# A change to a kernel

A Trainium2 kernel in raw Bass. Each change is traced through the code before it is run; then its result is given, and at the end why.

## The inputs

The reference program's inputs, by name, type and shape:

~~~text
L0_attn_a_x: float32 [8, 512, 128]
L0_attn_a_Wq: float32 [128, 128]
L0_attn_a_bq: float32 [128]
L0_attn_a_Wk: float32 [128, 128]
L0_attn_a_bk: float32 [128]
L0_attn_a_Wv: float32 [128, 128]
L0_attn_a_bv: float32 [128]
L0_attn_a_Wr: float32 [128, 512]
L0_attn_a_br: float32 [512]
L0_attn_a_Wo: float32 [128, 128]
L0_attn_a_bo: float32 [128]
L0_attn_b_W_qkv: float32 [768, 128]
L0_attn_b_W_proj: float32 [128, 256]
L0_attn_b_lambda_q1: float32 [8]
L0_attn_b_lambda_q2: float32 [8]
L0_attn_b_lambda_k1: float32 [8]
L0_attn_b_lambda_k2: float32 [8]
L0_ffn_Wg: float32 [128, 8]
L0_ffn_bg: float32 [8]
L0_ffn_W1: float32 [8, 128, 512]
L0_ffn_b1: float32 [8, 512]
L0_ffn_W2: float32 [8, 512, 128]
L0_ffn_b2: float32 [8, 128]
~~~

## The kernel

This version passes the check below. Parts that the changes do not touch are left out, as marked.

~~~python
from contextlib import ExitStack
import numpy as np
import concourse.bass as bass
from concourse import mybir
F32 = mybir.dt.float32
F16 = mybir.dt.float16
BF16 = mybir.dt.bfloat16
I32 = mybir.dt.int32
U32 = mybir.dt.uint32
ALU = mybir.AluOpType
ACT = mybir.ActivationFunctionType
AX = mybir.AxisListType.X
B = 8
S = 512
D = 128
T = B * S
NE = 8
FH = 512
FT = 4 * 7 + NE - 1
REG = 7 * S + 128
ROWW = 259
EPS = 1e-5
WEW = FH + 4 * D + D
BIAS = {"bv": (0, 128), "bo": (128, 128), "bg": (256, 8)}
BIASW = 3
NA, NBT = 6, 4
HLN = 6
DIRECT = 4
DIRECTS = 16 * 12
NB = 2 * B
NG = 4 * B + 8 * B
SCALE_A = float(1.0 / np.sqrt(40.0))
SCALE_B = float(8 ** -0.5)
SEGS = [(0, 3), (3, 8), (8, 14), (14, 16)]
NS = len(SEGS)
BLOCKS = [(k, t) for k, (lo, hi) in enumerate(SEGS) for t in range(4 * (hi - lo) + NE - 1)]
TAIL = [m for m, (k, t) in enumerate(BLOCKS) if k == NS - 1]
NM = len(BLOCKS)
M0 = TAIL[0]
OB = 0
RB = [1, 2, 3, 4, 5, 6, 7]
MOST = {"lead": 6, "score": 3, "smax": 4, "other": 3}
def first_of(b):
    return 4 * b if b < B else 4 * B + 8 * (b - B)
def batch_of(g):
    return g // 4 if g < 4 * B else B + (g - 4 * B) // 8
def end_of(b):
    return first_of(b + 1) - 1
def seg_of(b):
    return [k for k, (lo, hi) in enumerate(SEGS) if lo <= b < hi][0]
def closes(b):
    return b + 1 == SEGS[seg_of(b)][1]
def n_blocks(k):
    n = 4 * (SEGS[k][1] - SEGS[k][0]) + NE - 1
    return n - NE if k == NS - 1 else n
def tiles_of(b):
    n0 = NA * b if b < B else NA * B + NBT * (b - B)
    return range(n0, n0 + (NA if b < B else NBT))
def half_of_pair(g):
    return g < 4 * B and g % 2 == 0
def out_count(g):
    return (g + 1) // 2 if g < 4 * B else 2 * B + g - 4 * B + 1
def needs(g):
    gl, n0 = g - first_of(batch_of(g)), tiles_of(batch_of(g))[0]
    return (n0, n0 + 1, n0 + 2 + gl) if batch_of(g) < B else (n0 + gl // 4, n0 + 2 + gl // 4)
def v_count(b):
    return b + 1 if b < B else B + 2 * (b - B) + 2
def second_half(g):
    return g >= 4 * B and (g - 4 * B) % 8 >= 4
def added(g):
    return 0 if g < 4 * B else 4 * ((g - 4 * B) // 8) + max(0, (g - 4 * B) % 8 - 3)
def copied(sl):
    return DIRECTS if sl else 0
def first_column(n):
    return (n - 1 if n < 3 else n) if n < NA else n % NA
def put_count(n):
    return 48 * (n // HLN)
def quick0(b):
    return b < 2 or b == B
def quick1(b):
    return closes(b)
def tp_count(g):
    return copied(g % 4) + (32 * (g // 4) if g < 4 * B else 32 * (B - 1) + 16 * ((g - 4 * B) // 4 + 1))
AT_COUNT = [b + 1 if b < B else B + 2 * (b - B) + 2 for b in range(NB)]
GD = 17
RTN = 20
def weight_slot(m):
    if m < M0:
        return m % 7
    return f"t{m - M0}" if m < M0 + 5 else (m - 5) % 7
def weight_count(m):
    return 16 * sum(1 for o in range(m + 1) if weight_slot(o) == weight_slot(m))
def weight_before(m):
    old = [o for o in range(m) if weight_slot(o) == weight_slot(m)]
    return old[-1] if old else None
def x_sem(m):
    return (f"ldx{m % 6}", 16 * (m // 6 + 1)) if m < M0 else (f"ldxt{BLOCKS[m][1] % NE}", 16 * (BLOCKS[m][1] // NE + 1))
# ... lines 98 to 104 stand in the diff
    t, n = BLOCKS[m][1], n_blocks(NS - 1)
    return (f"sot{t}", 16) if t < n else ("sot", 16 * NE)
def ends_of_segment(k):
    ms = [m for m in range(NM) if BLOCKS[m][0] == k]
    return ms if k == NS - 1 else ms[-6:]
STAGES = {
    "smax": ("tensor", 0.216), "score": ("tensor", 0.216), "pv": ("tensor", 0.88), "mrow": ("tensor", 0.11), "oturn": ("tensor", 0.44),
    "hturn": ("tensor", 0.44), "feat": ("tensor", 0.86), "vproj": ("tensor", 1.1), "aturn": ("tensor", 0.44), "oproj": ("tensor", 1.1), "gturn": ("tensor", 0.44), "glogit": ("tensor", 0.92),
    "gplace": ("tensor", 0.21), "xturn": ("tensor", 0.11), "up": ("tensor", 0.89), "down": ("tensor", 0.89),
    "lead": ("tensor", 0.86), "lead_hi": ("scalar", 0.69), "lead_lo": ("vector", 0.75), "warm": ("tensor", 0.43),
    "rowmax": ("vector", 1.13), "normal": ("vector", 0.74), "join": ("gpsimd", 0.73), "split": ("gpsimd", 1.85), "ln_stats": ("vector", 1.3),
    "ln_apply": ("gpsimd", 3.14), "ln_apply_q": ("vector", 1.45), "columns": ("vector", 3.0),
    "resid": ("vector", 0.605),
    "gate_max": ("vector", 0.5), "gate_pick": ("vector", 0.3), "gate_slot": ("vector", 0.42), "route": ("vector", 0.47),
    "xcopy": ("scalar", 0.26), "plus_b2": ("vector", 0.35), "silu_b": ("vector", 0.605), "combine": ("vector", 0.27),
    "lambda_sums": ("vector", 0.5), "lambdas": ("vector", 0.3), "bias_parts": ("vector", 0.5),
    "expo": ("scalar", 0.49), "mcopy": ("scalar", 0.18), "ocopy": ("scalar", 0.49), "hcopy": ("scalar", 0.49), "raw": ("scalar", 0.5), "fhi": ("scalar", 0.585),
    "vcopy": ("scalar", 0.58), "b_hi": ("scalar", 1.05), "acopy": ("scalar", 0.49), "gcopy": ("scalar", 0.49),
    "gate_exp": ("scalar", 0.25), "silu_z": ("scalar", 0.48), "weigh": ("scalar", 0.265), "plus_p": ("gpsimd", 0.46), "mix": ("vector", 1.4), "wsum": ("tensor", 0.86), "silu_t": ("scalar", 0.49), "lambda_exp": ("scalar", 0.25),
    "index": ("gpsimd", 0.2), "ln_rstd": ("gpsimd", 1.36), "turned": ("gpsimd", 7.4), "silu_p": ("gpsimd", 2.64), "b_lo": ("gpsimd", 2.27), "scatter": ("gpsimd", 4.9), "send": ("gpsimd", 1.2),
    "xload": ("sync", 0.6), "setup": ("sync", 0.6), "put": ("sync", 1.8), "direct": ("sync", 3.6), "stack": ("sync", 1.2), "mput": ("sync", 0.6), "weights": ("sync", 1.1),
    "rows": ("sync", 1.1), "blank": ("sync", 0.6), "fill": ("sync", 9.0), "weights_b": ("sync", 0.6), "weights_p": ("sync", 0.6),
    "wload": ("sync", 1.0), "wstore": ("sync", 0.6),
}
TURN = 0.097
HOP = {"tensor": 0.21, "vector": 0.13, "scalar": 0.14, "gpsimd": 0.15, "sync": 0.05}
LANDS = {"direct": 2.5, "xload": 4.0, "setup": 3.0, "put": 5.5, "stack": 3.2, "mput": 2.0, "weights": 5.0, "rows": 4.2, "blank": 6.0, "weights_b": 4.0,
         "weights_p": 3.0, "wload": 14.0, "wstore": 8.0, "scatter": 4.0, "fill": 5.0, "send": 4.0}
FROM = [(19.77, 0.35), (33.0, 0.5), (82.0, 0.5), (100.00, 0.10)]
WEIGHT = {"tensor": 0.08, "vector": 0.0, "scalar": 0.0, "gpsimd": 0.0, "sync": 0.0}
def lands(stage, index, hop):
    if stage == "stack" and index[0] < 4 * B:
        return 7.0
    if stage == "put" and index[0] >= NA * B:
        return 2.6
    return LANDS.get(stage, hop)
MAIN = ("smax", "rowmax", "score", "expo", "pv")
ENGINES = ("tensor", "vector", "scalar", "gpsimd", "sync")
def schedule(ticks=False):
    clock = {"tensor": 0.0, "vector": 3.5, "scalar": 3.0, "gpsimd": 5.0, "sync": 1.8}
    order = {e: [] for e in ENGINES}
    ended, ring, marks = {}, {}, []
    rows_free, shape = [0.0] * 4, ["whole"]
    idle = {bank: 0.0 for bank in RB}
    holder = {bank: None for bank in RB}
    asked, blocked = {e: [] for e in ENGINES}, {}
    def after(*events):
        yield ("after", events)
    def do(rank, stage, *index, us=None, engine=None):
        yield from behind(stage, index)
        yield ("do", rank, stage, index, 0, us, engine)
    def fill_bank(rank, stage, *index, us=None):
        yield from behind(stage, index)
        yield ("do", rank, stage, index, 1, us, None)
    def fill_pair(rank, stage, *index):
        yield ("do", rank, stage, index, 2 if index[-1] % 4 < 3 else 1, None, None)
    def free_banks(n):
        best = None
        for bank in idle:
            if all(bank + i in idle for i in range(n)):
                parts = sum(1 for o in (bank - 1, bank + n) if o in idle)
                key = (max(idle[bank + i] for i in range(n)), parts, bank)
                if best is None or key < best:
                    best = key
        return best and (best[0], best[2], n)
    def find_banks(n, t, stage):
        kind = stage if stage in MOST else "other"
        held = sum(1 for bank in RB if bank not in idle and (holder[bank][0] if holder[bank][0] in MOST else "other") == kind)
        most = len(RB) if ("scored", (NG - 1,)) in ended else MOST[kind]
        if held >= most:
            return None
        pair, single = free_banks(2) if n == 2 and held + 2 <= most else None, free_banks(1)
        if single is None:
            return None
        if n == 2 and held > 1 and kind == "smax":
            return pair
        return pair if pair and pair[0] <= max(t, single[0]) else single
    def shape_of(stage, index):
        if stage in ("smax", "score") and index[0] >= 4 * B:
            return "rows"
# ... lines 185 to 189 left out
    def behind(stage, index):
        if stage in ("silu_b", "plus_b2", "silu_p", "silu_z", "combine", "weigh", "plus_p"):
            before = [m for m in range(index[0]) if on_pool(m) == on_pool(index[0])]
# ... lines 193 to 310 left out
    def setups():
        yield from do(-9, "bias_parts")
        ranks = (-9, -5, -4.9, -4.5, -4, -4, -1, 8, 8, 12)
        for i, n in enumerate((1, 4, 1, 1, 1, 1, 5, NS, 4, 2)):
# ... lines 315 to 432 left out
    def batch_ends():
        for b in range(NB):
# ... lines 435 to 468 left out
            if seg_of(b) == NS - 1:
# ... lines 470 to 479 left out
    def scattered(b, rank):
        yield from do(rank, "scatter", b)
        if closes(b) and seg_of(b) < NS - 1:
            yield from after(("route", (seg_of(b), 0)))
            yield from do(rank, "fill", seg_of(b))
    def rank_of(m):
        k, i = BLOCKS[m]
        return FROM[k][0] + FROM[k][1] * i
    def fetch_weights(ms):
        for m in ms:
            k, i = BLOCKS[m]
            rank = rank_of(m) - 1
            if k == NS - 1 and i < 5:
                rank = 60
                yield from after(("scored", (4 * B - 1,)))
            if k < NS - 1 or i >= NE:
                yield from after(("route", (k, 6)))
            yield from after(("wstore", (NE - 1,)))
            if weight_before(m) is not None:
                yield from after(("down", (weight_before(m),)))
            if k < NS - 1 and i > 2:
                yield ("behind", ("rows", (m - 3,)))
            yield from do(rank, "weights", m)
    def fetch_rows(ms):
        for m in ms:
            k, i = BLOCKS[m]
# ... lines 506 to 508 left out
            if k == NS - 1:
# ... lines 510 to 516 left out
            if k < NS - 1 or i >= NE:
                yield from after(("route", (k, 7)))
            yield from do(rank, "rows", m, us=0.46 if k == NS - 1 and i < NE else 1.1)
# ... lines 520 to 526 left out
    def expert(m):
        rank, tail = rank_of(m), BLOCKS[m][0] == NS - 1
        first, back_z = (M0, 6) if tail else (0, 2)
        if late(m):
# ... lines 531 to 545 left out
        if on_pool(m):
# ... lines 547 to 554 left out
        if on_pool(m):
# ... lines 556 to 663 left out
def build(nc, a):
    with ExitStack() as ctx:
# ... lines 666 to 720 left out
        WE = sb("WE", [128, 7, WEW], F32)
# ... lines 722 to 724 left out
        xs = [nc.dram_tensor(f"xs{i}", [NE * REG + 128, ROWW], F32, kind="Internal").ap() for i in range(NS)]
# ... lines 726 to 740 left out
            def wait_ge(self, name, value):
                if self.past.get(name, 0) < value:
                    self.eng.wait_ge(sem(name), value)
                    self.past[name] = value
# ... lines 745 to 751 left out
        def nth(m):
            return sum(1 for o in range(m + 1) if on_pool(o) == on_pool(m))
        def ready(what, m):
            return f"{what}{'p' if on_pool(m) else 'v'}", nth(m)
# ... lines 756 to 773 left out
        def freed(stage, *index):
            i = index[0]
            return {
# ... lines 777 to 787 left out
                "xturn": lambda: ("xt", i + 1),
                "wsum": lambda: ("mix", 2 * i + 1),
                "smax": lambda: ("mx", reduced[index]),
                "score": lambda: ("exp", scored[index]),
                "up": lambda: ("fz", nth(i)) if on_pool(i) else ("fsv", nth(i)),
                "down": lambda: ("fw", nth(i)) if on_pool(i) else ("fxv", nth(i)),
            }[stage]()
        def bank_of(stage, *index):
            return ring[stage, index][0][0], [freed(before[0], *before[1]) for _, before in ring[stage, index] if before]
        block = ctx.enter_context(nc.Block())
        @block.sync
        def _(eng):
            on = On(eng)
            def direct(g, w):
                on.wait_ge("split", 2 + g)
                if g > 1:
                    on.wait_ge("mr0", 16)
                for o in range(3):
                    i = 1 if o == 2 - w else 0
                    eng.dma_start(SA[96 + 8 * o:104 + 8 * o, g, w], HL[32 * g:32 * g + 32, 1 + w, i, :]).then_inc(sem(f"tp{g}"), 16)
                    eng.dma_start(SA[32 * o:32 * o + 32, g, w], HL[:, 2 + g, i, :]).then_inc(sem(f"tp{g}"), 16)
            def xload(b):
                on.wait_ge(f"scat{b % 4}", 64 * (b // 4))
                if b >= B:
                    for m in ends_of_segment(seg_of(b - B)):
                        on.wait_ge(*sent_sem(m))
                src = x_v if b < B else x2_v
                eng.dma_start(ROW[:, 4 * (b % 4):4 * (b % 4) + 4, 128:256], src[:, 4 * (b % B):4 * (b % B) + 4, :]).then_inc(
                    sem(f"ld_x{b % 4}"), 16)
            def put(n):
                i, done = n % HLN, sem(f"pw{n % HLN}")
                hi, lo = HL[:, i, 0, :], HL[:, i, 1, :]
                if n < NA * B:
                    b, x = n // NA, n % NA
                    on.wait_ge("split", n)
                    if b >= 3:
                        for sl in range(4):
                            on.wait_ge(f"tp{sl}", copied(sl) + 32 * (b - 2))
                    to = qka[b % 2]
                    if x < 2:
                        for o in range(3):
                            at = (384, 864)[x] + 32 * o
                            eng.dma_start(to[:, at:at + 32, :], lo if o == 2 - x else hi).then_inc(done, 16)
                    else:
                        high = HL[:, i, 0:1, :].broadcast_to([128, 2, 512])
                        eng.dma_start(to[x - 2, 0:256, :].rearrange("(o r) n -> r o n", o=2), high).then_inc(done, 16)
                        eng.dma_start(to[x - 2, 480:864, :].rearrange("(o r) n -> r o n", o=3)[:, 0:3:2, :], high).then_inc(done, 16)
                        low = HL[:, i, 1:2, :].broadcast_to([128, 2, 512])
                        eng.dma_start(to[x - 2, 256:960, :].rearrange("(o r) n -> r o n", o=2)[0:128], low).then_inc(done, 16)
                    return
                b, x = B + (n - NA * B) // NBT, (n - NA * B) % NBT
                on.wait_ge("bhi", (n - NA * B) // 2 + 1)
                on.wait_ge("blo", (n - NA * B) // 2 + 1)
                if b >= B + 2:
                    for sl in range(4):
                        on.wait_ge(f"tp{sl}", copied(sl) + 32 * (B - 1) + 32 * (b - 1 - B))
                w, s = x // 2, x % 2
                to = qkb[b % 2][4 * s:4 * s + 4, :, w, :].rearrange("g (j k) n -> (g j) k n", k=32)
                for o in range(3):
                    eng.dma_start(to[:, 8 * o:8 * o + 8, :], lo if o == 2 - w else hi).then_inc(done, 16)
            def stack(g):
                b, sl, gl = batch_of(g), g % 4, g - first_of(batch_of(g))
                on.wait_ge("st", scored_all[g - 4])
                for n in needs(g):
                    on.wait_ge(f"pw{n % HLN}", put_count(n))
                if b < B:
                    for w in range(2):
                        eng.dma_start(SA[0:120, sl, w].rearrange("p j n -> p (j n)"),
                                      qka[b % 2][gl, 480 * w:480 * w + 480, :].rearrange("(p j) n -> p (j n)", j=4)).then_inc(
                            sem(f"tp{sl}"), 16)
                else:
                    on.wait_ge("row24", 32)
                    eng.dma_start(SG[:, sl], qkb[b % 2][gl]).then_inc(sem(f"tp{sl}"), 16)
            def weights(m):
                k, t = BLOCKS[m]
                done = sem(f"ldw{weight_slot(m)}")
                w_ = block_place(m)[0]
                if k == NS - 1 and t < 5:
                    on.wait_ge("st", scored_all[4 * B - 1])
                on.wait_ge("wst0", 16)
# ... lines 868 to 873 stand in the diff
                on.wait_ge("rt", RTN * k + 18)
                at = FT + (t - NE if k == NS - 1 else t)
                v = eng.value_load(ri[0:1, k % 2, at:at + 1], min_val=0, max_val=(NE - 1) * 128)
                eng.dma_start(w_, wx[bass.ds(v, 128), :]).then_inc(done, 16)
            def wload(e):
                if e >= 2:
                    on.wait_ge("mix", 2 * (e - 2) + 2)
                if e >= 7:
                    on.wait_ge("wst0", 16)
                eng.dma_start(WE[:, e % 7, :], a["we"][128 * e:128 * e + 128, :]).then_inc(sem(f"wl{e % 2}"), 16)
                eng.dma_start(TH[:, e % 2, :], a["b1"][e].rearrange("(a n) -> a n", a=1).broadcast_to([128, FH])).then_inc(
                    sem(f"wl{e % 2}"), 16)
            def wstore(e):
                on.wait_ge("mix", 2 * e + 2)
                eng.dma_start(wx[128 * e:128 * e + 128, :], WE[:, e % 7, :]).then_inc(sem("wst" if e else "wst0"), 16)
            def rows(m):
                k, t = BLOCKS[m]
                x_ = block_place(m)[1]
                done, _ = x_sem(m)
                for b in range(max(SEGS[k][0], SEGS[k][1] - 4), SEGS[k][1]):
                    on.wait_ge(f"scat{b % 4}", 64 * (b // 4 + 1))
                if k == NS - 1:
                    on.wait_ge("st", scored_all[NG - 1])
                    on.wait_ge("blank", 16 * NE)
                    if t < NE:
                        eng.dma_start(x_, xs[k][REG * t:REG * t + 128, :]).then_inc(sem(done), 16)
                        return
                    on.wait_ge(*sent_sem(m - NE))
                else:
                    on.wait_ge("fill", 16 * NE * (k + 1))
                    if m >= 6:
                        on.wait_ge(*sent_sem(m - 6))
                on.wait_ge("pad", 16 * NS)
                on.wait_ge("rt", RTN * k + 20)
                at = t - NE if k == NS - 1 else t
                v = eng.value_load(ri[0:1, k % 2, at:at + 1], min_val=0, max_val=NE * REG)
                eng.dma_start(x_, xs[k][bass.ds(v, 128), :]).then_inc(sem(done), 16)
            def fill(k):
                on.wait_ge("rt", RTN * k + 2)
                for i in range(NE):
                    v = eng.value_load(ri[0:1, k % 2, 2 * FT + i:2 * FT + i + 1], min_val=i * REG, max_val=i * REG + 7 * S)
                    eng.dma_start(xs[k][bass.ds(v, 128), :], pad[:, :]).then_inc(sem("fill"), 16)
            def blank(i):
                k = NS - 1
                n = 4 * (SEGS[k][1] - SEGS[k][0])
                eng.dma_start(xs[k][i * REG:i * REG + 128 * n, :].rearrange("(t p) c -> p t c", p=128),
                              pad[:, :].rearrange("p (o c) -> p o c", o=1).broadcast_to([128, n, ROWW])).then_inc(sem("blank"), 16)
            def weights_b():
                on.wait_ge("pr", NA * B - 1)
                eng.dma_start(WA[:, 0:768], a["Wqkv"]).then_inc(sem("ld_wb"), 16)
            def weights_p():
                on.wait_ge("vp", B)
                on.wait_ge("op", B)
                eng.dma_start(WA[:, 768:1024].rearrange("p (c n) -> p c n", c=2), a["Wproj"]).then_inc(sem("ld_wp"), 16)
            def setup(i):
                if i in (0, 4, 5):
                    b = {0: 1, 4: 2, 5: 3}[i]
                    eng.dma_start(ROW[:, 4 * b:4 * b + 4, 128:256], x_v[:, 4 * b:4 * b + 4, :]).then_inc(sem(f"ld_x{b}"), 16)
                elif i == 1:
                    on.wait_ge("one", 2)
                    for sl in range(4):
                        eng.dma_start(SA[120:121, sl, 1].rearrange("p j n -> p (j n)"), one[0:4, 1, :]).then_inc(sem("row120"), 16)
                elif i == 2:
                    on.wait_ge("bs", 5)
                    eng.dma_start(bsd.rearrange("r (p c) -> p r c", p=128), bsp[:, :, :]).then_inc(sem("bsd"), 16)
                elif i == 3:
                    on.wait_ge("bsd", 16)
                    on.wait_ge("bz", 3)
                    eng.dma_start(BS[0:3, :], bsd).then_inc(sem("bsd"), 16)
                elif i == 6:
                    eng.dma_start(WG[:, :], a["Wg"]).then_inc(sem("ld_c"), 16)
                    eng.dma_start(CS[:, :, :], a["cs"]).then_inc(sem("ld_c"), 16)
                    eng.dma_start(c8[:, :], a["c8"]).then_inc(sem("ld_c"), 16)
                    eng.dma_start(e4[:, :], a["e4"]).then_inc(sem("ld_c"), 16)
                    eng.dma_start(tio[:, :], a["tio"]).then_inc(sem("ld_c"), 16)
                elif i == 7:
                    on.wait_ge("bz", 3)
                    for j in range(NS):
                        eng.dma_start(xs[j][NE * REG:NE * REG + 128, :], pad[:, :]).then_inc(sem("pad"), 16)
                elif i == 8:
# ... lines 954 to 961 left out
            eng.dma_start(FB[:, :], a["fb"]).then_inc(sem("ld_wa"), 16)
# ... lines 963 to 1281 left out
        def _(eng):
# ... lines 1283 to 1410 left out
            def route(k, i):
                b, tl, n, at = SEGS[k][1] - 1, k == NS - 1, n_blocks(k), RTN * k
# ... lines 1413 to 1469 left out
            def plus_b2(m):
# ... lines 1471 to 1473 left out
                eng.scalar_tensor_tensor(out=x_[:, 128:256], in0=w_[:, FH + 4 * D:WEW], scalar=x_[:, 256:257], in1=x_[:, 128:256],
                                         op0=ALU.mult, op1=ALU.add).then_inc(sem("fbp" if on_pool(m) else "fb"), 1)
# ... lines 1476 to 1480 left out
            def combine(m):
                x_ = block_place(m)[1]
                on.wait_ge("fo", m + 1)
                on.wait_ge("fb", nth(m))
# ... lines 1485 to 1515 left out
        def _(eng):
# ... lines 1517 to 1554 left out
            def b_lo(p):
                on.wait_ge("bhi", p + 1)
                for h in range(2):
                    hl = HL[:, (NA * B + 2 * p + h) % HLN, :, :]
                    lo = eng.tensor_tensor(hl[:, 1, :], RT[:, h, 0, :], hl[:, 0, :], ALU.subtract)
# ... lines 1560 to 1565 left out
            def scatter(b):
# ... lines 1567 to 1569 left out
                if k == NS - 1:
# ... lines 1571 to 1574 left out
            def silu_p(m):
                _, _, _, z, th = block_place(m)
                on.wait_ge("fth", m + 1)
                on.wait_ge("fz", nth(m))
                eng.tensor_tensor(th, th, z, ALU.mult).then_inc(sem("fq"), 1)
                on.wait_ge("fq", nth(m))
                eng.tensor_tensor(z, z, th, ALU.add).then_inc(sem("fsp"), 1)
            def plus_p(m):
                x_ = block_place(m)[1]
                on.wait_ge("fw", nth(m))
                on.wait_ge("fbp", nth(m))
                eng.tensor_tensor(x_[:, 128:256], x_[:, 128:256], x_[:, 0:128], ALU.add).then_inc(sem("fxp"), 1)
            def send(m):
                _, x_, _, _, _ = block_place(m)
                done, _ = sent_sem(m)
                dst = x2 if BLOCKS[m][0] < 2 else a["out"]
# ... lines 1591 to 1614 left out
            for k in range(2, NS):
# ... lines 1616 to 1626 left out
def kernel(**inputs):
# ... lines 1628 to 1641 left out
    fb = np.concatenate([by_row(i[pa + "bq"], 8), by_row(i[pa + "bk"], 8), by_row(i[pa + "br"], 32)]).reshape(NA, 128).T
# ... lines 1643 to 1654 left out
    fb = np.concatenate([fb, lb], axis=1)
    arrays = {
        "lw": lw, "x": i[pa + "x"].reshape(T, D), "Wq": wq, "Wk": wk, "Wv": i[pa + "Wv"], "Wr": wr, "fb": fb,
# ... lines 1658 to 1669 left out
~~~

## The check

Each version is built for the chip and then run in the instruction-level simulator with its race detector on. The run must end, and the outputs must be finite and agree with the reference within bounds. A version can fail by a data race, a semaphore race, a deadlock, NaN or inf, wrong values, a read of memory that it has not written, or a refusal by the build. The simulator fills memory that was never written with NaN and refuses most reads of bytes that still belong to an earlier tile.

## Change 1, to the kernel above

~~~diff
--- before.py
+++ after.py
@@ -98,7 +98,7 @@
 def late(m):
     return M0 - 12 <= m < M0
 def on_pool(m):
-    return 0 < BLOCKS[m][0] < NS - 1 and not late(m)
+    return 0 < BLOCKS[m][0] < NS - 1 and not late(m) and m % 3 != 2
 def sent_sem(m):
     if m < M0:
         return f"so{m % 6}", 16 * (m // 6 + 1)
@@ -868,6 +868,7 @@
                 on.wait_ge("wst", 16 * (NE - 1))
                 if weight_before(m) is not None:
                     on.wait_ge("fo", weight_before(m) + 1)
+                    on.wait_ge("fbp" if on_pool(weight_before(m)) else "fb", nth(weight_before(m)))
                 if k == NS - 1 and t < NE:
                     eng.dma_start(w_, wx[128 * t:128 * t + 128, :]).then_inc(done, 16)
                     return
~~~

### Trace

**Step 1, the hunks.**
- Hunk 1: `on_pool(m)` gains `m % 3 != 2`. Those blocks of segments 1 and 2 leave the GpSimd path for the VectorE path. This changes `nth`, `ready`, `freed`, `behind`, and the counts of `fz`, `fsv`, `fw`, `fxv`, `fb`, `fbp`, `fsp`, `fxp`, `fq`.
- Hunk 2: `weights(m)` on SyncE gains a wait on `fbp` or `fb` at `nth(weight_before(m))` before it overwrites weight slot `w_`.

**Step 2, the block numbers.** Segment sizes are `4*(hi-lo)+7`: 19, 27, 31 and 15. Segment 0 is m 0–18, segment 1 is 19–45, segment 2 is 46–76, the tail is 77–91. So `M0` = 77 and `late` covers 65–76.
- Before: pool blocks are 19–64, one run of 46.
- After: 20, 23, …, 62 (15 blocks) move to the vector path, leaving 31 on the pool.
- Vector counts: 0–18 give 1–19, m=20 gives 20, m=23 gives 21, m=62 gives 34, m=65 gives 35, m=91 gives 61.
- Pool counts: 19→1, 21→2, 22→3, 64→31.

**Step 3, do the class counts still name one block?** `nth` counts within the class, so a wait names block m only if each class increments in m order. `behind` gathers the earlier blocks with `on_pool(m) == on_pool(index[0])` for `silu_b`, `plus_b2`, `silu_p`, `silu_z`, `combine`, `weigh` and `plus_p`. It follows the new predicate, so `plus_b2(23)` is tied to 20 and `plus_b2(22)` to 21. What it yields from that list is left out (lines 193 on). Each of these semaphores has one incrementing engine in the printed lines: `fb` and `fbp` come from the VectorE `plus_b2`; `fsp`, `fq`, `fxp` from GpSimd. The Trainium skill, "PSUM — Partial Sum Buffer", states that the ScalarE, VectorE and GpSimdE queues are strict FIFO. A count then identifies its block.

**Step 4, do the global counts survive the interleave?** `fo` and `fth` are waited at `m + 1`. Both classes pass through `up`, `silu_t` and `down`, which hunk 1 does not visibly reroute. `silu_p(21)` waits `fth` ≥ 22 and `fz` ≥ 2. `combine(20)` waits `fo` ≥ 21 and `fb` ≥ 20. These agree with step 2. The bodies that increment `fo` and `fth` are left out.

**Step 5, is the new wait satisfiable?**
- `weights(7)`: before = 0, waits `fb` ≥ 1.
- `weights(26)`: before = 19, waits `fbp` ≥ 1.
- `weights(27)`: before = 20, waits `fb` ≥ 20.
- `weights(82)`: slot (82−5)%7 = 0, before = 70, waits `fb` ≥ 40.
- `weights(77..81)` use slots `t0`–`t4` with no predecessor.

All values are reached, since `plus_b2` increments `sem("fbp" if on_pool(m) else "fb")` by the same predicate. For the earlier block the scheduler's `fetch_weights` waits only on `("down", weight_before(m))`, so could SyncE block on a `plus_b2` that needs a later SyncE item? `plus_b2(o)` reads `w_` and `x_` of block o. `down(o)` needs both loaded, so `weights(o)` and `rows(o)` sit ahead of `weights(o+7)` on the SyncE queue. A cycle would need a VectorE stage ahead of `plus_b2(o)` to depend on a SyncE item behind `weights(o+7)`. That needs `plus_b2(o)` placed after the modelled end of `down(o)`. The position of `plus_b2` in `expert` is left out; no printed line forms the cycle.

**Step 6, the weight slot overwrite.** `plus_b2` reads `w_[:, FH + 4 * D:WEW]`, columns 1024–1151, on VectorE. Directly, `fo` covers only the TensorE reads. With pool and vector blocks mixed, is the slot refilled under that read? The new wait on `fb`/`fbp` is attached to that very `scalar_tensor_tensor`, so the write-after-read is ordered.

**Step 7, the row slot `x_`.** `rows(m)` waits `sent_sem(m - 6)`, one semaphore per m%6. Since 6 is a multiple of 3, slot reuse keeps the class, for instance 20→26. `send` follows `fxp` or `fxv` through `ready`. The lines of its wait and DMA are left out.

**Step 8, the `z`/`th` buffers.** `expert` uses `back_z` = 2 outside the tail, so m reuses the buffers of m−2. Classes now differ: 21 (pool) precedes 23 (vector), 20 (vector) precedes 22 (pool), 19 precedes 21. Is the earlier reader finished? Where the guard is the global `fo` of m−2, `down` follows `silu_b` or `silu_p` in either class. The `th` reads in `silu_p` end before `fsp`. The actual guards in `silu_z`, `silu_b` and `silu_t` are left out, so this stays open.

**Step 9, PSUM banks.** `freed` gives `up` as `fz` or `fsv` and `down` as `fw` or `fxv`, per block by `on_pool(i)`. For a pool block `up` is read by `silu_t` and `silu_z`; for a vector block by `silu_t` and `silu_b`. The ring is recomputed by `schedule`, so the guards track the new classes. GpSimd touches only SBUF operands in `silu_p` and `plus_p`. No buffer or operand is added.

**Step 10, forecast.** No printed line yields a certain fault. Possible ones, in order: a race on the `z`/`th` slots across classes (step 8, unseen guards), then a queue-order deadlock from the new schedule (step 5). The riskiest new access is the refill of `w_` against `plus_b2`'s bias read, closed by `on.wait_ge("fbp" if on_pool(weight_before(m)) else "fb", nth(weight_before(m)))`. The version is expected to pass.

Verdict before the run: it passes the check (chance of passing: 66 in 100).

### Result

The version passed the check. It also gave the right result on a Trainium2 chip.

## Why change 1 passed

A near version failed with a data race:

~~~text
RaceCondition: Single-core race (core 0)
WRITE(WE) without proper synchronization with prior op READ(WE) which is DVE instruction #1891, but this WRITE is only synchronized with DVE instructions through #1890. The current op is SDMA packets on HWDGE queue of SP (qSPDynamicHW) engines 0,1,2,3,4,5,6,7,8,9,10,11,12,13,14,15 (#616 on engine 0).
[cut]
~~~

From that version to this one:

~~~diff
--- before.py
+++ after.py
@@ -869,4 +869,5 @@
                 if weight_before(m) is not None:
                     on.wait_ge("fo", weight_before(m) + 1)
+                    on.wait_ge("fbp" if on_pool(weight_before(m)) else "fb", nth(weight_before(m)))
                 if k == NS - 1 and t < NE:
                     eng.dma_start(w_, wx[128 * t:128 * t + 128, :]).then_inc(done, 16)
~~~

The exposed place is the refill of a weight slot. Blocks before `M0` share `WE` by `m % 7`, so `weights(m)` overwrites what block m−7 used. The older guard, `on.wait_ge("fo", weight_before(m) + 1)`, follows `down` on TensorE. `plus_b2` also reads the slot, `in0=w_[:, FH + 4 * D:WEW]`, on VectorE, and signals only `fb` or `fbp`. The added wait on `"fbp" if on_pool(weight_before(m)) else "fb"` at `nth(weight_before(m))` holds the SP DMA until that read has completed.

The rule comes from the message: a DMA write from the SP queue needs a wait chain covering every earlier compute reader. Without the line, WRITE(WE) from the SP queue was synchronized with DVE only through #1890, while READ(WE) was #1891. The message does not name the stages. The one added line stands in `weights` and waits on the counts that, in the printed lines, only `plus_b2` raises; with it the race is gone. That points to `weights` as the write and `plus_b2`, the only printed VectorE reader of `w_`, as #1891.

In the passing kernel the `fo` wait was the only wait in `weights` on the earlier block's own use of the slot. No printed line by itself orders `plus_b2` before the refill there. Likely it sat ahead of a VectorE instruction that the refill already waited on through other waits, and the new `on_pool` mix moved it behind; the deciding lines are left out. One right chip result does not show the race window; no chip run of the near version is shown.

The trace in hindsight. The forecast was right. Step 6 decided it: it named the `plus_b2` read of columns 1024–1151 against the refill and the wait that closes it, the pair that the near version's race points to. Two statements fail on recount, and neither changes the verdict. Step 7's "slot reuse keeps the class" can fail at the borders of the blocks 19–64: 13→19 goes from the vector path to the pool and 64→70 goes back. The printed wait `sent_sem(m - 6)` is numbered by m alone, so it does not depend on the class. Step 8 lists "19 precedes 21" under differing classes, but both blocks are on the pool. Steps 3, 4, 5, 7, 8 and 9 rested partly on left-out lines; step 6's "`fo` covers only the TensorE reads" and step 9's list of bank readers were inferred, not printed. The `z`/`th` race of step 8 and the deadlock of step 5 did not occur in the checked version. The trace ranked those doubts but never asked what protected the slot before the change.

To carry over. When a change moves blocks between engine paths and so reorders a queue, list every engine that reads a reused DMA-filled slot and check that the refill waits on each reader's own semaphore and count, or on a wait chain that covers that reader, not only on the matmul's.
